# A change to a kernel

A Trainium2 kernel in raw Bass. Each change is traced through the code before it is run; then its result is given, and at the end why.

## The kernel

This version passes the check below.

~~~python
from contextlib import ExitStack
import numpy as np
import concourse.bass as bass
from concourse import mybir
P = 128
B = 512
D = 128
N_FIELDS = 26
N_SLOTS = 27
N1, N2 = 512, 256
TILES = B // P
Q = 4
G = P // Q
PAD = 32
ONEHOT = [0, 4, 7, 11, 12, 13, 15]
OH_CHUNKS = 8
OH_K = 1000 // OH_CHUNKS
GATHERED = [f for f in range(N_FIELDS) if f not in ONEHOT]
NG = len(GATHERED)
NO = len(ONEHOT)
SLOT_FIELD = [N_FIELDS] + GATHERED + ONEHOT
FULL_BANKS = (NG - 1) // 4
BANK_SLOTS = [range(4 * n + 1, 4 * n + 5) for n in range(FULL_BANKS)] + [range(4 * FULL_BANKS + 1, NG), range(NG, NG + 1)]
BANK_SLOTS = [slots for slots in BANK_SLOTS if slots]
NT = len(BANK_SLOTS)
TR_OUT = [(NT + 1) // 2, NT // 2]
DVE_CHUNKS = ((0, 1), (2, 3, 4))
SHARED = 5
SHARED_COLS = 128
ACT_COLS = (OH_CHUNKS - SHARED) * B - SHARED_COLS
WARM_UP = (4, 4)
TABLES = 2
WEIGHTS = 6 * 16
NJ = N_SLOTS - 1
SET_G = 4
SETS = G // SET_G
GRAM_BANKS = 3
RECTS = [(1, 2)] + [(j, 3) for j in range(3, N_SLOTS, 3)]
NC = 3
def rect_at(r):
    return sum(nj * (j0 + nj - 1) for j0, nj in RECTS[:r])
N_PACKED = rect_at(len(RECTS))
assert N_PACKED <= NC * P
ACT_RECTS_EARLY = [8, 7, 6]
ACT_RECTS_LATE = [5, 4]
EARLY_J = RECTS[6][0] - 1
ALU = mybir.AluOpType
ACT = mybir.ActivationFunctionType
F32 = mybir.dt.float32
F16 = mybir.dt.float16
F32R = mybir.dt.float32r
BF16 = mybir.dt.bfloat16
I32 = mybir.dt.int32
def tower(nc, dense, ids, ids_by_field, tables, w1_pairs, w1_dense, b1, w2, b2, w3, out):
    with ExitStack() as ctx:
        def sb(name, shape, dt=F32):
            return ctx.enter_context(nc.sbuf_tensor(name, shape, dt))
        def psum(name, shape):
            return ctx.enter_context(nc.psum_tensor(name, shape, F32))
        def sem(name):
            return ctx.enter_context(nc.semaphore(name))
        ids_sb = sb("ids_sb", [P, TILES, N_FIELDS], I32)
        dense_sb = sb("dense_sb", [P, TILES, D])
        rows = sb("rows", [P, TILES, NG, D])
        xt = sb("xt", [P, TILES, P, PAD])
        dense_t = sb("dense_t", [P, TILES, P])
        gram_sb = sb("gram_sb", [P, NJ, G])
        pairs = sb("pairs", [P, NJ, PAD])
        packed = sb("packed", [P, NC * P])
        pairs_t = sb("pairs_t", [P, NC, P])
        h1 = sb("h1", [P, N1 // P, P])
        h2 = sb("h2", [P, N2 // P, P])
        y_sb = sb("y_sb", [P, TILES])
        w1p_sb = sb("w1p_sb", [P, NC, N1])
        w1d_sb = sb("w1d_sb", [P, N1])
        w2_sb = sb("w2_sb", [P, N1 // P, N2])
        w3_sb = sb("w3_sb", [P, N2 // P])
        b1_sb = sb("b1_sb", [P, N1 // P])
        b2_sb = sb("b2_sb", [P, N2 // P])
        ident = sb("ident", [P, P])
        zeros = sb("zeros", [P, B], BF16)
        row_of = sb("row_of", [P, OH_CHUNKS], I32)
        field_of = sb("field_of", [NO, NO], I32)
        row_f = sb("row_f", [P, OH_CHUNKS])
        row_neg = sb("row_neg", [P, OH_CHUNKS])
        field_ids = sb("field_ids", [NO, B], I32)
        field_ids16 = sb("field_ids16", [NO, B], F16)
        select = sb("select", [NO, NO, OH_K], F16)
        distance = sb("distance", [P, ACT_COLS])
        onehot = sb("onehot", [P, 2, OH_CHUNKS, B], F32R)
        table = sb("table", [P, TABLES, OH_CHUNKS, D])
        high = sb("high", [P, 2, OH_CHUNKS, D], F32R)
        low = sb("low", [P, 2, OH_CHUNKS, D], F32R)
        tr_ps = [psum(f"tr_ps{i}", [P, 4, P]) for i in range(2)]
        gram_ps = [psum(f"gram_ps{i}", [P, 512]) for i in range(GRAM_BANKS)]
        act_ps = psum("act_ps", [P, 512])
        dve_ps = psum("dve_ps", [P, 512])
        top_ps = psum("top_ps", [P, 4, P])
        pick_ps = gram_ps[1:]
        ids_ps_dve = [dve_ps, gram_ps[0]]
        ids_ps_act = [act_ps[:], top_ps[:].rearrange("p c n -> p (c n)")]
        h1_ps = [act_ps[:, 0:P], act_ps[:, P:2 * P], dve_ps[:, 0:P], dve_ps[:, P:2 * P]]
        h1_ps_last = [act_ps[:, 0:P], tr_ps[1][:, 0, :], dve_ps[:, 0:P], tr_ps[0][:, 0, :]]
        h2_ps = [top_ps[:, 0, :], top_ps[:, 1, :]]
        h2_ps_last = [act_ps[:, 0:P], dve_ps[:, 0:P]]
        y_ps = top_ps[:, 2, 0:1]
        ids_in = sem("ids_in")
        dense_in = sem("dense_in")
        weights_in = sem("weights_in")
        field_ids_in = sem("field_ids_in")
        table_in = [sem(f"table_in{i}") for i in range(TABLES)]
        gathered = [[sem(f"gathered{t}_{n}") for n in range(NT)] for t in range(TILES)]
        zeros_ready = sem("zeros_ready")
        ident_zero = sem("ident_zero")
        ident_ready = sem("ident_ready")
        row_ready = sem("row_ready")
        pad_zero = sem("pad_zero")
        row_f_ready = sem("row_f_ready")
        row_neg_ready = sem("row_neg_ready")
        select_ready = sem("select_ready")
        ids16_ready = sem("ids16_ready")
        ids_spread = sem("ids_spread")
        distance_ready = sem("distance_ready")
        high_ready = sem("high_ready")
        onehot_dve = sem("onehot_dve")
        onehot_act = sem("onehot_act")
        low_ready = sem("low_ready")
        pick_done = sem("pick_done")
        pick_out = sem("pick_out")
        dense_ready = sem("dense_ready")
        dense_out = sem("dense_out")
        tr_ready = sem("tr_ready")
        tr_out_dve = sem("tr_out_dve")
        tr_out_act = sem("tr_out_act")
        gram_ready = sem("gram_ready")
        gram_out_dve = sem("gram_out_dve")
        gram_out_act = sem("gram_out_act")
        pairs_ready = sem("pairs_ready")
        packed_dve = sem("packed_dve")
        packed_act = sem("packed_act")
        back_ready = sem("back_ready")
        back_out_dve = sem("back_out_dve")
        back_out_act = sem("back_out_act")
        h1_ready = sem("h1_ready")
        h1_out_dve = sem("h1_out_dve")
        h1_out_act = sem("h1_out_act")
        h2_ready = sem("h2_ready")
        h2_out_dve = sem("h2_out_dve")
        h2_out_act = sem("h2_out_act")
        y_ready = sem("y_ready")
        y_out = sem("y_out")
        stored = sem("stored")
        block = ctx.enter_context(nc.Block())
        def gram_block(s, q):
            return gram_sb[PAD * q:PAD * q + NJ, :, s * SET_G:(s + 1) * SET_G]
        def gram_block_ps(s, q):
            v = gram_ps[s % GRAM_BANKS][PAD * q:PAD * q + NJ, 0:SET_G * Q * NJ].rearrange("i (g n) -> i g n", g=SET_G)
            return v[:, :, q * NJ:(q + 1) * NJ].rearrange("i g j -> i j g")
        def high_half(ap):
            v = ap.bitcast(BF16)
            return v.rearrange("p c (d h) -> p c d h", h=2)[:, :, :, 1]
        def group_order(bank, w):
            return bank[:, 0:w, :].rearrange("d s (q g) -> d g q s", q=Q)
        def tile_slots(t, n):
            slots = BANK_SLOTS[n]
            return xt[:, t, :, slots[0]:slots[-1] + 1].rearrange("d (g q) s -> d g q s", q=Q)
        def rect(r):
            j0, nj = RECTS[r]
            ni = j0 + nj - 1
            to = packed[:, rect_at(r):rect_at(r) + nj * ni].rearrange("p (j i) -> p j i", j=nj)
            return to, pairs[:, j0 - 1:j0 - 1 + nj, 0:ni]
        @block.sync
        def _(sp):
            sp.dma_start(ids_sb[:], ids.rearrange("(p t) f -> p t f", t=TILES)).then_inc(ids_in, 16)
            for o in range(NO):
                if o >= TABLES:
                    sp.wait_ge(low_ready, o - TABLES + 1)
                sp.dma_start(table[0:OH_K, o % TABLES], tables[ONEHOT[o]].rearrange("(p c) d -> p c d", c=OH_CHUNKS)
                             ).then_inc(table_in[o % TABLES], 16)
                if o == TABLES - 1:
                    sp.dma_start(dense_sb[:], dense.rearrange("(p t) d -> p t d", t=TILES)).then_inc(dense_in, 16)
                    sp.dma_start(w1p_sb[:], w1_pairs).then_inc(weights_in, 16)
                    sp.dma_start(w1d_sb[:], w1_dense).then_inc(weights_in, 16)
                    sp.dma_start(w2_sb[:], w2.rearrange("(c k) n -> k c n", k=P)).then_inc(weights_in, 16)
                    sp.dma_start(w3_sb[:], w3).then_inc(weights_in, 16)
                    sp.dma_start(b1_sb[:], b1).then_inc(weights_in, 16)
                    sp.dma_start(b2_sb[:], b2).then_inc(weights_in, 16)
            sp.wait_ge(y_out, TILES)
            sp.dma_start(out.rearrange("(p t) o -> p (t o)", t=TILES), y_sb[:]).then_inc(stored, 16)
            sp.wait_ge(stored, 16)
        @block.gpsimd
        def _(pool):
            pool.memset(ident[:], 0.0).then_inc(ident_zero, 1)
            pool.iota(field_of[:], pattern=[[OH_CHUNKS, NO]], base=0, channel_multiplier=0).then_inc(row_ready, 1)
            pool.iota(row_of[:], pattern=[[1, OH_CHUNKS]], base=0, channel_multiplier=OH_CHUNKS).then_inc(row_ready, 1)
            pool.wait_ge(ident_zero, 1)
            pool.affine_select(out=ident[:], in_=ident[:], compare_op=ALU.not_equal, fill=1.0, base=0,
                               pattern=[[-1, P]], channel_multiplier=1).then_inc(ident_ready, 1)
            pool.wait_ge(ids_in, 16)
            for t in range(TILES):
                for n in range(NT):
                    for s in BANK_SLOTS[n]:
                        f = SLOT_FIELD[s]
                        pool.indirect_dma_start(rows[:, t, s - 1, :], None, tables[f],
                                                bass.IndirectOffsetOnAxis(ids_sb[:, t, f:f + 1], 0)
                                                ).then_inc(gathered[t][n], 16)
        @block.scalar
        def _(act):
            act.dma_start(field_ids[:], ids_by_field).then_inc(field_ids_in, 16)
            def picked(o):
                act.wait_ge(pick_done, o + 1)
                act.activation(xt[:, :, :, NG + 1 + o], pick_ps[o % 2][:].rearrange("d (t p) -> d t p", t=TILES),
                               ACT.Copy).then_inc(pick_out, 1)
            def transposed(t, banks):
                for n in banks:
                    if n % 2 == 1:
                        act.wait_ge(tr_ready, t * NT + (n + 1))
                        act.activation(tile_slots(t, n), group_order(tr_ps[1], len(BANK_SLOTS[n])), ACT.Copy
                                       ).then_inc(tr_out_act, 1)
            def gram(t):
                for s in range(SETS):
                    act.wait_ge(gram_ready, t * SETS + (s + 1))
                    for q in (0, 1):
                        last = act.activation(gram_block(s, q), gram_block_ps(s, q), ACT.Copy)
                    last.then_inc(gram_out_act, 1)
            def back(n):
                act.wait_ge(back_ready, n)
                act.activation(pairs_t[:, 0:NC - 1, :].rearrange("k c p -> k (c p)"), gram_ps[0][:, 0:(NC - 1) * P],
                               ACT.Copy).then_inc(back_out_act, 1)
            def first_layer(n):
                act.wait_ge(h1_ready, n * (N1 // P))
                for m in (0, 1):
                    act.activation(h1[:, m, :], h1_ps[m], ACT.Relu, bias=b1_sb[:, m:m + 1]).then_inc(h1_out_act, 1)
            def second_layer(n):
                act.wait_ge(h2_ready, n)
                for m in (0, 1):
                    last = act.activation(h2[:, m, :], h2_ps[m], ACT.Relu, bias=b2_sb[:, m:m + 1])
                last.then_inc(h2_out_act, 1)
            def third_layer(n):
                act.wait_ge(y_ready, n)
                act.activation(y_sb[:, bass.ds(n - 1, 1)], y_ps, ACT.Copy).then_inc(y_out, 1)
            def pack(n):
                act.wait_ge(pairs_ready, 2 * n)
                for r in ACT_RECTS_EARLY:
                    act.activation(*rect(r), ACT.Copy)
                act.wait_ge(pairs_ready, 2 * n + 1)
                for r in ACT_RECTS_LATE:
                    last = act.activation(*rect(r), ACT.Copy)
                last.then_inc(packed_act, 1)
            def step(t, third):
                if third:
                    transposed(t, (0, 1))
                pack(t)
                if third:
                    second_layer(t - 1)
                back(t)
                transposed(t, (2, 3))
                if third:
                    third_layer(t - 1)
                transposed(t, range(4, NT))
                first_layer(t)
                gram(t)
            def act_part(c):
                return (0, SHARED_COLS) if c == SHARED else ((c - SHARED) * B - SHARED_COLS, 0)
            def onehots(o):
                act.wait_ge(ids_spread, o + 1)
                if o:
                    act.wait_ge(onehot_act, o)
                for c in range(SHARED, OH_CHUNKS):
                    at, cols = act_part(c)
                    last = act.activation(distance[0:OH_K, at:at + B - cols], ids_ps_act[o % 2][0:OH_K, cols:], ACT.Abs,
                                          bias=row_neg[0:OH_K, c:c + 1])
                last.then_inc(distance_ready, 1)
                if o >= 2:
                    act.wait_ge(pick_done, o - 1)
                act.wait_ge(table_in[o % TABLES], 16 * (o // TABLES + 1))
                act.activation(high[0:OH_K, o % 2], table[0:OH_K, o % TABLES], ACT.Copy).then_inc(high_ready, 1)
                act.wait_ge(distance_ready, o + 1)
                act.activation(onehot[0:OH_K, o % 2].rearrange("k c b -> k (c b)")[:, OH_CHUNKS * B - ACT_COLS:],
                               distance[0:OH_K], ACT.Relu, scale=-1.0, bias=1.0).then_inc(onehot_act, 1)
            act.wait_ge(row_f_ready, 1)
            act.activation(row_neg[:], row_f[:], ACT.Copy, scale=-1.0).then_inc(row_neg_ready, 1)
            act.wait_ge(row_neg_ready, 1)
            for o in range(NO):
                if o == NO - 1:
                    transposed(0, (0, 1))
                onehots(o)
                if o >= 1:
                    picked(o - 1)
                if o == 2:
                    act.wait_ge(dense_ready, 1)
                    act.activation(xt[:, :, :, 0].rearrange("d t (g q) -> d t g q", q=Q),
                                   tr_ps[0][:, :, :].rearrange("d t (q g) -> d t g q", q=Q), ACT.Copy)
                    act.activation(dense_t[:], tr_ps[0][:, :, :], ACT.Copy).then_inc(dense_out, 1)
            transposed(0, range(2, NT))
            act.wait_ge(zeros_ready, 1)
            act.activation(xt[:, :, :, N_SLOTS:PAD].rearrange("d t p s -> d (t p) s"),
                           zeros[:].rearrange("d (b s) -> d b s", s=1).to_broadcast([P, B, PAD - N_SLOTS]), ACT.Copy
                           ).then_inc(pad_zero, 1)
            picked(NO - 1)
            transposed(1, (0, 1))
            act.wait_ge(pairs_ready, 1)
            gram(0)
            act.wait_ge(weights_in, WEIGHTS)
            step(1, False)
            with act.Fori(2, TILES) as t:
                step(t, True)
            pack(TILES)
            second_layer(TILES - 1)
            back(TILES)
            third_layer(TILES - 1)
            for k, m in enumerate((0, 1)):
                act.wait_ge(h1_ready, (TILES - 1) * (N1 // P) + 2 * k + 1)
                act.activation(h1[:, m, :], h1_ps_last[m], ACT.Relu, bias=b1_sb[:, m:m + 1]).then_inc(h1_out_act, 1)
            act.wait_ge(h2_ready, TILES)
            act.activation(h2[:, 0, :], h2_ps_last[0], ACT.Relu, bias=b2_sb[:, 0:1]).then_inc(h2_out_act, 1)
            third_layer(TILES)
        @block.vector
        def _(dve):
            dve.memset(zeros[:], 0.0).then_inc(zeros_ready, 1)
            dve.wait_ge(row_ready, 2)
            dve.tensor_copy(row_f[:], row_of[:]).then_inc(row_f_ready, 1)
            dve.wait_ge(row_f_ready, 1)
            dve.tensor_scalar(select[:], field_of[:].rearrange("k (o p) -> k o p", p=1).to_broadcast([NO, NO, OH_K]),
                              row_f[0:NO, 0:1], None, ALU.is_equal).then_inc(select_ready, 1)
            dve.wait_ge(field_ids_in, 16)
            dve.tensor_copy(field_ids16[:], field_ids[:]).then_inc(ids16_ready, 1)
            def transposed(t, banks):
                for n in banks:
                    if n % 2 == 0:
                        dve.wait_ge(tr_ready, t * NT + (n + 1))
                        dve.tensor_copy(tile_slots(t, n), group_order(tr_ps[0], len(BANK_SLOTS[n]))
                                        ).then_inc(tr_out_dve, 1)
            for o in range(NO):
                b = o % 2
                if o == NO - 1:
                    transposed(0, (0, 1))
                dve.wait_ge(ids_spread, o + 1)
                if o >= 2:
                    dve.wait_ge(pick_done, o - 1)
                for cs in DVE_CHUNKS:
                    shape = [OH_K, len(cs), B]
                    dve.tensor_tensor(onehot[0:OH_K, b, cs[0]:cs[-1] + 1],
                                      ids_ps_dve[b][0:OH_K].rearrange("k (c b) -> k c b", c=1).to_broadcast(shape),
                                      row_f[0:OH_K, cs[0]:cs[-1] + 1].rearrange("k (c b) -> k c b", b=1
                                                                                ).to_broadcast(shape),
                                      ALU.is_equal).then_inc(onehot_dve, 1)
                dve.tensor_scalar(onehot[0:OH_K, b, SHARED, 0:SHARED_COLS], ids_ps_dve[b][0:OH_K, 0:SHARED_COLS],
                                  row_f[0:OH_K, SHARED:SHARED + 1], None, ALU.is_equal).then_inc(onehot_dve, 1)
                dve.wait_ge(high_ready, o + 1)
                dve.tensor_tensor(low[0:OH_K, b], table[0:OH_K, o % TABLES], high[0:OH_K, b].bitcast(F32),
                                  ALU.subtract).then_inc(low_ready, 1)
            dve.memset(packed[:, N_PACKED:], 0.0)
            dve.memset(gram_sb[:], 0.0).then_inc(pairs_ready, 1)
            def gram(t):
                for s in range(SETS):
                    dve.wait_ge(gram_ready, t * SETS + (s + 1))
                    for q in (2, 3):
                        last = dve.tensor_copy(gram_block(s, q), gram_block_ps(s, q))
                    last.then_inc(gram_out_dve, 1)
            def squares(n):
                dve.wait_ge(gram_out_act, n * SETS)
                dve.wait_ge(gram_out_dve, n * SETS)
                for j in (slice(EARLY_J, NJ), slice(0, EARLY_J)):
                    dve.transpose(pairs[:, j].rearrange("p j i -> p (j i)"), gram_sb[:, j].rearrange("p j g -> p (j g)")
                                  ).then_inc(pairs_ready, 1)
            def pack(n):
                dve.wait_ge(pairs_ready, 2 * n + 1)
                for r in range(len(RECTS)):
                    if r not in ACT_RECTS_EARLY + ACT_RECTS_LATE:
                        last = dve.tensor_copy(*rect(r))
                last.then_inc(packed_dve, 1)
            def back(n):
                dve.wait_ge(back_ready, n)
                dve.tensor_copy(pairs_t[:, NC - 1, :], gram_ps[1][:, 0:P]).then_inc(back_out_dve, 1)
            def first_layer(n):
                dve.wait_ge(h1_ready, n * (N1 // P))
                for m in (2, 3):
                    dve.tensor_scalar(h1[:, m, :], h1_ps[m], b1_sb[:, m:m + 1], 0.0, ALU.add, ALU.max
                                      ).then_inc(h1_out_dve, 1)
            transposed(0, range(2, NT))
            transposed(1, (0, 1))
            gram(0)
            dve.wait_ge(weights_in, WEIGHTS)
            squares(1)
            pack(1)
            back(1)
            transposed(1, range(2, NT))
            first_layer(1)
            gram(1)
            with dve.Fori(2, TILES) as t:
                squares(t)
                pack(t)
                transposed(t, (0, 1))
                back(t)
                transposed(t, range(2, NT))
                first_layer(t)
                gram(t)
            squares(TILES)
            pack(TILES)
            back(TILES)
            for k, m in enumerate((2, 3)):
                dve.wait_ge(h1_ready, (TILES - 1) * (N1 // P) + 2 * k + 2)
                dve.tensor_scalar(h1[:, m, :], h1_ps_last[m], b1_sb[:, m:m + 1], 0.0, ALU.add, ALU.max
                                  ).then_inc(h1_out_dve, 1)
            dve.wait_ge(h2_ready, TILES + 1)
            dve.tensor_scalar(h2[:, 1, :], h2_ps_last[1], b2_sb[:, 1:2], 0.0, ALU.add, ALU.max
                              ).then_inc(h2_out_dve, 1)
        @block.tensor
        def _(pe):
            def spread(o):
                for ps in (ids_ps_dve[o % 2], ids_ps_act[o % 2]):
                    last = pe.matmul(ps[0:OH_K], select[:, o, :], field_ids16[:], start=True, stop=True)
                last.then_inc(ids_spread, 1)
            def pick(o, part):
                b = o % 2
                if part == 0:
                    if o >= 2:
                        pe.wait_ge(pick_out, o - 1)
                    pe.wait_ge(high_ready, o + 1)
                    weights = high[0:OH_K, b]
                else:
                    pe.wait_ge(low_ready, o + 1)
                    weights = low[0:OH_K, b]
                for c in range(OH_CHUNKS):
                    if part == 0:
                        if c < SHARED:
                            made = [c in cs for cs in DVE_CHUNKS].index(True) + 1
                        else:
                            made = len(DVE_CHUNKS) + 1
                            pe.wait_ge(onehot_act, o + 1)
                        pe.wait_ge(onehot_dve, (len(DVE_CHUNKS) + 1) * o + made)
                    last = pe.matmul(pick_ps[b][:], weights[:, c, :], onehot[0:OH_K, b, c, :],
                                     start=(c == 0 and part == 0), stop=(c == OH_CHUNKS - 1 and part == 1))
                if part == 1:
                    last.then_inc(pick_done, 1)
            def transposes(t, banks):
                for n in banks:
                    pe.wait_ge(gathered[t][n], 16 * len(BANK_SLOTS[n]))
                    out_of = (tr_out_dve, tr_out_act)[n % 2]
                    before = t * TR_OUT[n % 2] + n // 2
                    if before:
                        pe.wait_ge(out_of, before)
                    elif n == 0:
                        pe.wait_ge(dense_out, 1)
                    for s in BANK_SLOTS[n]:
                        last = pe.transpose(tr_ps[n % 2][:, s - BANK_SLOTS[n][0], :], rows[:, t, s - 1, :], ident[:])
                    last.then_inc(tr_ready, 1)
            def gram(t):
                pe.wait_ge(tr_out_dve, (t + 1) * TR_OUT[0])
                pe.wait_ge(tr_out_act, (t + 1) * TR_OUT[1])
                for s in range(SETS):
                    if s >= GRAM_BANKS:
                        pe.wait_ge(gram_out_act, t * SETS + s - GRAM_BANKS + 1)
                        pe.wait_ge(gram_out_dve, t * SETS + s - GRAM_BANKS + 1)
                    for k in range(SET_G):
                        g = s * SET_G + k
                        group = xt[:, t, Q * g:Q * (g + 1), :]
                        weights = group.rearrange("d q i -> d (q i)")[:, 0:(Q - 1) * PAD + NJ]
                        last = pe.matmul(gram_ps[s % GRAM_BANKS][0:(Q - 1) * PAD + NJ, k * Q * NJ:(k + 1) * Q * NJ],
                                         weights, group[:, :, 1:N_SLOTS], start=True, stop=True)
                    last.then_inc(gram_ready, 1)
            def dense_part(t):
                if t:
                    pe.wait_ge(h1_out_act, 2 * t)
                    pe.wait_ge(h1_out_dve, 2 * t)
                ps = h1_banks(t)
                for m in range(N1 // P):
                    pe.matmul(ps[m], w1d_sb[:, m * P:(m + 1) * P], dense_t[:, t, :],
                              start=(m % 2 == 0 or t == TILES - 1), stop=False, skip_group_check=True)
            def back(t):
                pe.wait_ge(packed_act, t + 1)
                pe.wait_ge(packed_dve, t + 1)
                for c in range(NC):
                    last = pe.transpose(gram_ps[0][:, c * P:(c + 1) * P] if c < NC - 1 else gram_ps[1][:, 0:P],
                                        packed[:, c * P:(c + 1) * P], ident[:])
                last.then_inc(back_ready, 1)
            def h1_banks(t):
                return h1_ps_last if t == TILES - 1 else h1_ps
            def first_layer(t, parts):
                pe.wait_ge(back_out_act, t + 1)
                pe.wait_ge(back_out_dve, t + 1)
                for m in parts:
                    for c in range(NC):
                        last = pe.matmul(h1_banks(t)[m], w1p_sb[:, c, m * P:(m + 1) * P], pairs_t[:, c, :],
                                         start=False, stop=(c == NC - 1), skip_group_check=True)
                    last.then_inc(h1_ready, 1)
            def second_layer(t):
                if t:
                    pe.wait_ge(y_out, t)
                pe.wait_ge(h1_out_act, 2 * t + 2)
                pe.wait_ge(h1_out_dve, 2 * t + 2)
                for m in range(N2 // P):
                    for c in range(N1 // P):
                        last = pe.matmul(h2_ps[m], w2_sb[:, c, m * P:(m + 1) * P], h1[:, c, :],
                                         start=(c == 0), stop=(c == N1 // P - 1))
                last.then_inc(h2_ready, 1)
            def second_layer_last(t):
                for k, c in enumerate((0, 2, 1, 3)):
                    pe.wait_ge((h1_out_act, h1_out_dve)[c // 2], 2 * t + 1 + k // 2)
                    if k == 0:
                        pe.wait_ge(h1_out_dve, 2 * t + 1)
                    for m in range(N2 // P):
                        last = pe.matmul(h2_ps_last[m], w2_sb[:, c, m * P:(m + 1) * P], h1[:, c, :],
                                         start=(k == 0), stop=(k == 3))
                        if k == 3:
                            last.then_inc(h2_ready, 1)
            def third_layer(t):
                pe.wait_ge(h2_out_act, t + 1)
                if t:
                    pe.wait_ge(y_out, t)
                for c in range(N2 // P):
                    if t == TILES - 1 and c == 1:
                        pe.wait_ge(h2_out_dve, 1)
                    last = pe.matmul(y_ps, h2[:, c, :], w3_sb[:, c:c + 1], start=(c == 0),
                                     stop=(c == N2 // P - 1))
                last.then_inc(y_ready, 1)
            pe.wait_ge(zeros_ready, 1)
            for _ in range(WARM_UP[0]):
                pe.matmul(tr_ps[1][:].rearrange("p s n -> p (s n)"), zeros[:, 0:P], zeros[:], start=True, stop=True)
            pe.wait_ge(select_ready, 1)
            pe.wait_ge(ids16_ready, 1)
            spread(0)
            spread(1)
            for _ in range(WARM_UP[1]):
                pe.matmul(tr_ps[1][:].rearrange("p s n -> p (s n)"), zeros[:, 0:P], zeros[:], start=True, stop=True)
            for o in range(NO - 1):
                pick(o, 0)
                if o + 2 < NO:
                    spread(o + 2)
                pick(o, 1)
                if o == NO - 3:
                    transposes(0, (0, 1))
                if o == NO - 2:
                    transposes(0, (2, 3))
                if o == 1:
                    pe.wait_ge(ident_ready, 1)
                    pe.wait_ge(dense_in, 16)
                    for t in range(TILES):
                        last = pe.transpose(tr_ps[0][:, t, :], dense_sb[:, t, :], ident[:])
                    last.then_inc(dense_ready, 1)
            pick(NO - 1, 0)
            transposes(0, range(4, NT))
            pick(NO - 1, 1)
            transposes(1, (0, 1))
            pe.wait_ge(pad_zero, 1)
            pe.wait_ge(pick_out, NO)
            gram(0)
            for t in range(1, TILES):
                if t == 1:
                    pe.wait_ge(weights_in, WEIGHTS)
                    dense_part(0)
                    transposes(1, (2, 3))
                    back(0)
                else:
                    transposes(t, (0, 1))
                    dense_part(t - 1)
                    second_layer(t - 2)
                    back(t - 1)
                    transposes(t, (2, 3))
                    third_layer(t - 2)
                first_layer(t - 1, (0, 2))
                if t < TILES - 1:
                    transposes(t, range(4, NT))
                first_layer(t - 1, (1,))
                if t == TILES - 1:
                    transposes(t, range(4, NT))
                first_layer(t - 1, (3,))
                gram(t)
            second_layer(TILES - 2)
            dense_part(TILES - 1)
            back(TILES - 1)
            third_layer(TILES - 2)
            first_layer(TILES - 1, (0, 2, 1, 3))
            second_layer_last(TILES - 1)
            third_layer(TILES - 1)
def pair_row(i, j):
    a, b = sorted((SLOT_FIELD[i], SLOT_FIELD[j]))
    return a * (2 * N_SLOTS - a - 1) // 2 + (b - a - 1)
def kernel(**inputs):
    import concourse.bacc as bacc
    from concourse.bass_utils import run_bass_kernel_spmd as run
    a = {k: np.ascontiguousarray(v) for k, v in inputs.items()}
    w1 = a["W_top1"]
    n_pairs = N_SLOTS * (N_SLOTS - 1) // 2
    w1_pairs = np.zeros((P, NC, N1), w1.dtype)
    for r, (j0, nj) in enumerate(RECTS):
        for j in range(j0, j0 + nj):
            for i in range(j):
                c, k = divmod(rect_at(r) + (j - j0) * (j0 + nj - 1) + i, P)
                w1_pairs[k, c] = w1[pair_row(i, j)]
    laid = {
        "dense": a["r_dense_x"],
        "ids": a["ids"],
        "ids_by_field": np.ascontiguousarray(
            a["ids"].reshape(Q, G, TILES, N_FIELDS).transpose(3, 2, 1, 0).reshape(N_FIELDS, B)[ONEHOT]),
        "w1_pairs": w1_pairs,
        "w1_dense": np.ascontiguousarray(w1[n_pairs:]),
        "b1": np.ascontiguousarray(a["b_top1"].reshape(N1 // P, P).T),
        "w2": a["W_top2"],
        "b2": np.ascontiguousarray(a["b_top2"].reshape(N2 // P, P).T),
        "w3": np.ascontiguousarray(a["W_top3"].reshape(N2 // P, P).T),
    }
    for f in range(N_FIELDS):
        laid[f"table{f}"] = a[f"tbl_{f}"]
    nc = bacc.Bacc("TRN2", target_bir_lowering=False, num_devices=1)
    ap = {k: nc.dram_tensor(k, v.shape, mybir.dt.from_np(v.dtype), kind="ExternalInput").ap() for k, v in laid.items()}
    out = nc.dram_tensor("y", (B, 1), F32, kind="ExternalOutput").ap()
    tower(nc, ap["dense"], ap["ids"], ap["ids_by_field"], [ap[f"table{f}"] for f in range(N_FIELDS)],
          ap["w1_pairs"], ap["w1_dense"], ap["b1"], ap["w2"], ap["b2"], ap["w3"], out)
    return run(nc, [laid], core_ids=[0]).results[0]["y"]
~~~

## The check

Each version is built for the chip and then run in the instruction-level simulator with its race detector on. The run must end, and the outputs must be finite and agree with the reference within bounds. A version can fail by a data race, a semaphore race, a deadlock, NaN or inf, wrong values, a read of memory that it has not written, or a refusal by the build. The simulator fills memory that was never written with NaN and refuses most reads of bytes that still belong to an earlier tile.

## Change 1, to the kernel above

~~~diff
--- before.py
+++ after.py
@@ -15,7 +15,8 @@
 ONEHOT = [0, 4, 7, 11, 12, 13, 15]
 OH_CHUNKS = 8
 OH_K = 1000 // OH_CHUNKS
-GATHERED = [f for f in range(N_FIELDS) if f not in ONEHOT]
+LATE = 17
+GATHERED = [LATE] + [f for f in range(N_FIELDS) if f not in ONEHOT + [LATE]]
 NG = len(GATHERED)
 NO = len(ONEHOT)
 SLOT_FIELD = [N_FIELDS] + GATHERED + ONEHOT
@@ -28,7 +29,7 @@
 SHARED = 5
 SHARED_COLS = 128
 ACT_COLS = (OH_CHUNKS - SHARED) * B - SHARED_COLS
-WARM_UP = (4, 4)
+WARM_UP = (6, 8)
 TABLES = 2
 WEIGHTS = 6 * 16
 NJ = N_SLOTS - 1
@@ -80,12 +81,12 @@
         ident = sb("ident", [P, P])
         zeros = sb("zeros", [P, B], BF16)
         row_of = sb("row_of", [P, OH_CHUNKS], I32)
-        field_of = sb("field_of", [NO, NO], I32)
+        field_of = sb("field_of", [NO + 1, NO + 1], I32)
         row_f = sb("row_f", [P, OH_CHUNKS])
         row_neg = sb("row_neg", [P, OH_CHUNKS])
-        field_ids = sb("field_ids", [NO, B], I32)
-        field_ids16 = sb("field_ids16", [NO, B], F16)
-        select = sb("select", [NO, NO, OH_K], F16)
+        field_ids = sb("field_ids", [NO + 1, B], I32)
+        field_ids16 = sb("field_ids16", [NO + 1, B], F16)
+        select = sb("select", [NO + 1, NO + 1, OH_K], F16)
         distance = sb("distance", [P, ACT_COLS])
         onehot = sb("onehot", [P, 2, OH_CHUNKS, B], F32R)
         table = sb("table", [P, TABLES, OH_CHUNKS, D])
@@ -101,6 +102,8 @@
         ids_ps_act = [act_ps[:], top_ps[:].rearrange("p c n -> p (c n)")]
         h1_ps = [act_ps[:, 0:P], act_ps[:, P:2 * P], dve_ps[:, 0:P], dve_ps[:, P:2 * P]]
         h1_ps_last = [act_ps[:, 0:P], tr_ps[1][:, 0, :], dve_ps[:, 0:P], tr_ps[0][:, 0, :]]
+        late_ids_ps = top_ps[:, 0, :]
+        late_ps = top_ps[:, 3, :]
         h2_ps = [top_ps[:, 0, :], top_ps[:, 1, :]]
         h2_ps_last = [act_ps[:, 0:P], dve_ps[:, 0:P]]
         y_ps = top_ps[:, 2, 0:1]
@@ -127,6 +130,8 @@
         low_ready = sem("low_ready")
         pick_done = sem("pick_done")
         pick_out = sem("pick_out")
+        late_onehot = sem("late_onehot")
+        late_out = sem("late_out")
         dense_ready = sem("dense_ready")
         dense_out = sem("dense_out")
         tr_ready = sem("tr_ready")
@@ -151,6 +156,8 @@
         y_out = sem("y_out")
         stored = sem("stored")
         block = ctx.enter_context(nc.Block())
+        def rows_by_dma(t, n):
+            return [s for s in BANK_SLOTS[n] if not (t == TILES - 1 and SLOT_FIELD[s] == LATE)]
         def gram_block(s, q):
             return gram_sb[PAD * q:PAD * q + NJ, :, s * SET_G:(s + 1) * SET_G]
         def gram_block_ps(s, q):
@@ -172,10 +179,10 @@
         @block.sync
         def _(sp):
             sp.dma_start(ids_sb[:], ids.rearrange("(p t) f -> p t f", t=TILES)).then_inc(ids_in, 16)
-            for o in range(NO):
+            for o, f in enumerate(ONEHOT + [LATE]):
                 if o >= TABLES:
                     sp.wait_ge(low_ready, o - TABLES + 1)
-                sp.dma_start(table[0:OH_K, o % TABLES], tables[ONEHOT[o]].rearrange("(p c) d -> p c d", c=OH_CHUNKS)
+                sp.dma_start(table[0:OH_K, o % TABLES], tables[f].rearrange("(p c) d -> p c d", c=OH_CHUNKS)
                              ).then_inc(table_in[o % TABLES], 16)
                 if o == TABLES - 1:
                     sp.dma_start(dense_sb[:], dense.rearrange("(p t) d -> p t d", t=TILES)).then_inc(dense_in, 16)
@@ -191,7 +198,7 @@
         @block.gpsimd
         def _(pool):
             pool.memset(ident[:], 0.0).then_inc(ident_zero, 1)
-            pool.iota(field_of[:], pattern=[[OH_CHUNKS, NO]], base=0, channel_multiplier=0).then_inc(row_ready, 1)
+            pool.iota(field_of[:], pattern=[[OH_CHUNKS, NO + 1]], base=0, channel_multiplier=0).then_inc(row_ready, 1)
             pool.iota(row_of[:], pattern=[[1, OH_CHUNKS]], base=0, channel_multiplier=OH_CHUNKS).then_inc(row_ready, 1)
             pool.wait_ge(ident_zero, 1)
             pool.affine_select(out=ident[:], in_=ident[:], compare_op=ALU.not_equal, fill=1.0, base=0,
@@ -199,7 +206,7 @@
             pool.wait_ge(ids_in, 16)
             for t in range(TILES):
                 for n in range(NT):
-                    for s in BANK_SLOTS[n]:
+                    for s in rows_by_dma(t, n):
                         f = SLOT_FIELD[s]
                         pool.indirect_dma_start(rows[:, t, s - 1, :], None, tables[f],
                                                 bass.IndirectOffsetOnAxis(ids_sb[:, t, f:f + 1], 0)
@@ -217,12 +224,18 @@
                         act.wait_ge(tr_ready, t * NT + (n + 1))
                         act.activation(tile_slots(t, n), group_order(tr_ps[1], len(BANK_SLOTS[n])), ACT.Copy
                                        ).then_inc(tr_out_act, 1)
-            def gram(t):
-                for s in range(SETS):
+            def gram(t, sets=range(SETS)):
+                for s in sets:
                     act.wait_ge(gram_ready, t * SETS + (s + 1))
                     for q in (0, 1):
                         last = act.activation(gram_block(s, q), gram_block_ps(s, q), ACT.Copy)
                     last.then_inc(gram_out_act, 1)
+            def split_late(half):
+                if half == 0:
+                    act.wait_ge(pick_done, NO - 1)
+                    act.wait_ge(table_in[NO % TABLES], 16 * (NO // TABLES + 1))
+                c = slice(half * (OH_CHUNKS // 2), (half + 1) * (OH_CHUNKS // 2))
+                act.activation(high[0:OH_K, NO % 2, c], table[0:OH_K, NO % TABLES, c], ACT.Copy).then_inc(high_ready, 1)
             def back(n):
                 act.wait_ge(back_ready, n)
                 act.activation(pairs_t[:, 0:NC - 1, :].rearrange("k c p -> k (c p)"), gram_ps[0][:, 0:(NC - 1) * P],
@@ -255,6 +268,10 @@
                     second_layer(t - 1)
                 back(t)
                 transposed(t, (2, 3))
+                if not third:
+                    act.wait_ge(pick_done, NO + 1)
+                    act.activation(rows[:, TILES - 1, SLOT_FIELD.index(LATE) - 1, :], late_ps, ACT.Copy
+                                   ).then_inc(late_out, 1)
                 if third:
                     third_layer(t - 1)
                 transposed(t, range(4, NT))
@@ -280,6 +297,10 @@
                                distance[0:OH_K], ACT.Relu, scale=-1.0, bias=1.0).then_inc(onehot_act, 1)
             act.wait_ge(row_f_ready, 1)
             act.activation(row_neg[:], row_f[:], ACT.Copy, scale=-1.0).then_inc(row_neg_ready, 1)
+            act.wait_ge(zeros_ready, 1)
+            act.activation(xt[:, :, :, N_SLOTS:PAD].rearrange("d t p s -> d (t p) s"),
+                           zeros[:].rearrange("d (b s) -> d b s", s=1).to_broadcast([P, B, PAD - N_SLOTS]), ACT.Copy
+                           ).then_inc(pad_zero, 1)
             act.wait_ge(row_neg_ready, 1)
             for o in range(NO):
                 if o == NO - 1:
@@ -293,14 +314,13 @@
                                    tr_ps[0][:, :, :].rearrange("d t (q g) -> d t g q", q=Q), ACT.Copy)
                     act.activation(dense_t[:], tr_ps[0][:, :, :], ACT.Copy).then_inc(dense_out, 1)
             transposed(0, range(2, NT))
-            act.wait_ge(zeros_ready, 1)
-            act.activation(xt[:, :, :, N_SLOTS:PAD].rearrange("d t p s -> d (t p) s"),
-                           zeros[:].rearrange("d (b s) -> d b s", s=1).to_broadcast([P, B, PAD - N_SLOTS]), ACT.Copy
-                           ).then_inc(pad_zero, 1)
             picked(NO - 1)
             transposed(1, (0, 1))
             act.wait_ge(pairs_ready, 1)
-            gram(0)
+            for s in range(SETS):
+                gram(0, (s,))
+                if s in (0, 1):
+                    split_late(s)
             act.wait_ge(weights_in, WEIGHTS)
             step(1, False)
             with act.Fori(2, TILES) as t:
@@ -321,8 +341,8 @@
             dve.wait_ge(row_ready, 2)
             dve.tensor_copy(row_f[:], row_of[:]).then_inc(row_f_ready, 1)
             dve.wait_ge(row_f_ready, 1)
-            dve.tensor_scalar(select[:], field_of[:].rearrange("k (o p) -> k o p", p=1).to_broadcast([NO, NO, OH_K]),
-                              row_f[0:NO, 0:1], None, ALU.is_equal).then_inc(select_ready, 1)
+            dve.tensor_scalar(select[:], field_of[:].rearrange("k (o p) -> k o p", p=1).to_broadcast([NO + 1, NO + 1, OH_K]),
+                              row_f[0:NO + 1, 0:1], None, ALU.is_equal).then_inc(select_ready, 1)
             dve.wait_ge(field_ids_in, 16)
             dve.tensor_copy(field_ids16[:], field_ids[:]).then_inc(ids16_ready, 1)
             def transposed(t, banks):
@@ -350,14 +370,27 @@
                 dve.wait_ge(high_ready, o + 1)
                 dve.tensor_tensor(low[0:OH_K, b], table[0:OH_K, o % TABLES], high[0:OH_K, b].bitcast(F32),
                                   ALU.subtract).then_inc(low_ready, 1)
-            dve.memset(packed[:, N_PACKED:], 0.0)
-            dve.memset(gram_sb[:], 0.0).then_inc(pairs_ready, 1)
-            def gram(t):
-                for s in range(SETS):
+            def gram(t, sets=range(SETS)):
+                for s in sets:
                     dve.wait_ge(gram_ready, t * SETS + (s + 1))
                     for q in (2, 3):
                         last = dve.tensor_copy(gram_block(s, q), gram_block_ps(s, q))
                     last.then_inc(gram_out_dve, 1)
+            def onehot_late(half):
+                c0, n = half * (OH_CHUNKS // 2), OH_CHUNKS // 2
+                if half == 0:
+                    dve.wait_ge(ids_spread, NO + 1)
+                    dve.wait_ge(pick_done, NO - 1)
+                dve.tensor_tensor(onehot[0:OH_K, NO % 2, c0:c0 + n, 0:P],
+                                  late_ids_ps[0:OH_K].rearrange("k (c b) -> k c b", c=1).to_broadcast([OH_K, n, P]),
+                                  row_f[0:OH_K, c0:c0 + n].rearrange("k (c b) -> k c b", b=1
+                                                                     ).to_broadcast([OH_K, n, P]),
+                                  ALU.is_equal).then_inc(late_onehot, 1)
+            def rest_late(half):
+                dve.wait_ge(high_ready, NO + half + 1)
+                c = slice(half * (OH_CHUNKS // 2), (half + 1) * (OH_CHUNKS // 2))
+                dve.tensor_tensor(low[0:OH_K, NO % 2, c], table[0:OH_K, NO % TABLES, c],
+                                  high[0:OH_K, NO % 2, c].bitcast(F32), ALU.subtract).then_inc(low_ready, 1)
             def squares(n):
                 dve.wait_ge(gram_out_act, n * SETS)
                 dve.wait_ge(gram_out_dve, n * SETS)
@@ -379,8 +412,16 @@
                     dve.tensor_scalar(h1[:, m, :], h1_ps[m], b1_sb[:, m:m + 1], 0.0, ALU.add, ALU.max
                                       ).then_inc(h1_out_dve, 1)
             transposed(0, range(2, NT))
+            dve.memset(packed[:, N_PACKED:], 0.0)
+            dve.memset(gram_sb[:], 0.0).then_inc(pairs_ready, 1)
             transposed(1, (0, 1))
-            gram(0)
+            dve.wait_ge(pairs_ready, 1)
+            for s in range(SETS):
+                gram(0, (s,))
+                if s in (1, 2):
+                    onehot_late(s - 1)
+                elif s in (3, 4):
+                    rest_late(s - 3)
             dve.wait_ge(weights_in, WEIGHTS)
             squares(1)
             pack(1)
@@ -434,9 +475,23 @@
                                      start=(c == 0 and part == 0), stop=(c == OH_CHUNKS - 1 and part == 1))
                 if part == 1:
                     last.then_inc(pick_done, 1)
+            def pick_late(part):
+                if part == 0:
+                    pe.wait_ge(late_onehot, 2)
+                    pe.wait_ge(high_ready, NO + 2)
+                else:
+                    pe.wait_ge(low_ready, NO + 2)
+                values = (high, low)[part]
+                for c in range(OH_CHUNKS):
+                    last = pe.matmul(late_ps, onehot[0:OH_K, NO % 2, c, 0:P], values[0:OH_K, NO % 2, c, :],
+                                     start=(c == 0 and part == 0), stop=(c == OH_CHUNKS - 1 and part == 1))
+                if part == 1:
+                    last.then_inc(pick_done, 1)
             def transposes(t, banks):
                 for n in banks:
-                    pe.wait_ge(gathered[t][n], 16 * len(BANK_SLOTS[n]))
+                    pe.wait_ge(gathered[t][n], 16 * len(rows_by_dma(t, n)))
+                    if t == TILES - 1 and SLOT_FIELD.index(LATE) in BANK_SLOTS[n]:
+                        pe.wait_ge(late_out, 1)
                     out_of = (tr_out_dve, tr_out_act)[n % 2]
                     before = t * TR_OUT[n % 2] + n // 2
                     if before:
@@ -521,9 +576,9 @@
             pe.wait_ge(select_ready, 1)
             pe.wait_ge(ids16_ready, 1)
             spread(0)
-            spread(1)
             for _ in range(WARM_UP[1]):
                 pe.matmul(tr_ps[1][:].rearrange("p s n -> p (s n)"), zeros[:, 0:P], zeros[:], start=True, stop=True)
+            spread(1)
             for o in range(NO - 1):
                 pick(o, 0)
                 if o + 2 < NO:
@@ -543,6 +598,8 @@
             transposes(0, range(4, NT))
             pick(NO - 1, 1)
             transposes(1, (0, 1))
+            pe.matmul(late_ids_ps[0:OH_K], select[:, NO, :], field_ids16[:, (TILES - 1) * P:], start=True, stop=True
+                      ).then_inc(ids_spread, 1)
             pe.wait_ge(pad_zero, 1)
             pe.wait_ge(pick_out, NO)
             gram(0)
@@ -551,10 +608,14 @@
                     pe.wait_ge(weights_in, WEIGHTS)
                     dense_part(0)
                     transposes(1, (2, 3))
+                    pick_late(0)
                     back(0)
+                    pick_late(1)
                 else:
                     transposes(t, (0, 1))
                     dense_part(t - 1)
+                    if t == 2:
+                        pe.wait_ge(late_out, 1)
                     second_layer(t - 2)
                     back(t - 1)
                     transposes(t, (2, 3))
@@ -592,8 +653,9 @@
     laid = {
         "dense": a["r_dense_x"],
         "ids": a["ids"],
-        "ids_by_field": np.ascontiguousarray(
-            a["ids"].reshape(Q, G, TILES, N_FIELDS).transpose(3, 2, 1, 0).reshape(N_FIELDS, B)[ONEHOT]),
+        "ids_by_field": np.concatenate([
+            a["ids"].reshape(Q, G, TILES, N_FIELDS).transpose(3, 2, 1, 0).reshape(N_FIELDS, B)[ONEHOT],
+            a["ids"].reshape(P, TILES, N_FIELDS).transpose(2, 1, 0).reshape(N_FIELDS, B)[[LATE]]]),
         "w1_pairs": w1_pairs,
         "w1_dense": np.ascontiguousarray(w1[n_pairs:]),
         "b1": np.ascontiguousarray(a["b_top1"].reshape(N1 // P, P).T),
~~~

### Trace

1. The hunks in order.
- `GATHERED` begins with field 17, giving slot 1, bank 0. `WARM_UP` becomes (6, 8).
- `field_of`, `field_ids`, `field_ids16`, `select` grow from 7 to 8.
- `late_ids_ps` is `top_ps[:, 0, :]`; `late_ps` is `top_ps[:, 3, :]`. New semaphores are `late_onehot` and `late_out`.
- `rows_by_dma` drops slot 1 at t=3. SP loads an eighth table, and Pool skips one gather.
- ACT gains `split_late`, a copy of `late_ps` into `rows`, and an earlier pad write.
- DVE moves two memsets and gains `onehot_late` and `rest_late`.
- PE gains `pick_late`, a late spread, waits on `late_out`, and a later `spread(1)`.
- The host adds one row to `ids_by_field`.

2. Constants. NG stays 19 and NO 7. Banks are slots 1-4, 5-8, 9-12, 13-16, 17-18 and 19, so NT=6 and TR_OUT=[3,3]. `SLOT_FIELD.index(17)` is 1, so the late row lands in `rows[:, 3, 0, :]`. `pair_row` reads `SLOT_FIELD`, so the W1 layout follows the new order. SBUF sums to about 203,800 bytes per partition, against the roughly 208 KiB usable that the Trainium skill gives in "SBUF — State Buffer". It fits with some 9,000 bytes spare.

3. Selector. `field_of` column 7 holds 56 and `row_f[7, 0]` is 8*7=56, so `select[:, 7, :]` has ones in row 7 only. The late spread takes a stationary operand of [8,125] and a moving one of [8,128] into `top_ps[0:125, 0, :]`. Is the column order right? The host row is `reshape(P, TILES, F).transpose(2,1,0)`, so index 3*128+p is sample 4p+3, which is the sample `rows[p, 3]` stands for. The fields in `ONEHOT` keep their (t, g, q) order. The concatenation is [8,512], matching `field_ids`.

4. Table slot. At o=7 SP waits `low_ready >= 6` and writes `table[0:125, 1]`. The last user of that slot was o=5, whose low subtraction makes `low_ready` 6 and comes after its high copy. `table_in[1]` reaches 64 after o=1,3,5,7, and ACT waits 16*(7//2+1)=64. Does table 17 have 1000 rows? `"(p c) d -> p c d"` with c=8 must give 125 partitions; the table shapes are not printed, so this remains unproved.

5. Reuse of buffer 1 of `high`, `low` and `onehot`. Its last reader is pick(5), and `pick_done` 6 says that is finished. ACT waits 6 in `split_late(0)`; DVE waits 6 in `onehot_late(0)`, ahead of `rest_late`. ACT's old chunks 5-7 of that one-hot were written before pick(5) through `onehot_act` 6. No overwrite precedes a read.

6. Counts. `high_ready` is 7 after the loop, then 8 and 9. DVE waits 8 and 9; PE waits 9. `low_ready` goes 7, 8, 9 and `pick_late(1)` waits 9. `late_onehot` reaches 2. `ids_spread` reaches 8, the value DVE awaits. `pick_done` reaches 8, which ACT awaits in `step(1, False)`. Each of these semaphores is raised by one engine only.

7. The `top_ps` bank. Before the late spread, its last content was spread(5), read by ACT's `Abs`; PE waited `onehot_act` 6 inside pick(5), after that read. Could PE write the bank while DVE reads `late_ids_ps`? `pick_late(0)` first waits `late_onehot` 2, so both DVE reads are done. After `pick_late(1)`, ACT reads `late_ps`; PE meanwhile uses `act_ps`, `dve_ps`, the `tr_ps` and `gram_ps` banks. The next `top_ps` write is `second_layer(0)` at t=2, behind `pe.wait_ge(late_out, 1)`. The bank-collision danger stated under "PSUM — Partial Sum Buffer" in the Trainium skill is shut out.

8. Accumulation. `pick_late` begins with start=True at c=0 of part 0 and continues after `back(0)`. That back writes `gram_ps[0]` and `gram_ps[1]`; nothing clears the written-bits of `top_ps` in between. The product is onehot.T [128,125] times values [125,128], giving sample rows by D as `rows` needs. High plus low restores the fp32 table value. Both operands are F32R and written under that type.

9. Operand legality. `onehot_late` has one PSUM input, [125,1,128] broadcast to [125,4,128], and one SBUF input; all start at partition 0. `rest_late` reads two SBUF tensors from partition 0. `split_late` copies [125,4,128].

10. Deadlock by hand. SETS is 8. PE issues the late spread, then waits `pad_zero` and `pick_out` 7, both met by earlier ACT work, then gram(0). ACT drains set 0, does `split_late(0)`, drains set 1, does `split_late(1)`; its waits look only at past PE work and a table load that needs `low_ready` 6. DVE after set 1 needs `ids_spread` 8, already issued; after sets 3 and 4 it needs `high_ready` 8 and 9, which ACT issues after sets 0 and 1. PE then reaches `pick_late(0)`, `back(0)`, `pick_late(1)`. `back(0)` needs packing, which follows DVE's `squares(1)` and needs nothing from `pick_late`. ACT passes `back(1)`, then `transposed(1, (2, 3))`, whose PE side preceded `pick_late(0)`, then awaits `pick_done` 8. PE gives that before asking for `back_out`. No cycle appears.

11. Final tile gather. `transposes(3, (0, 1))` waits 16*3=48 on `gathered[3][0]`; Pool issues three gathers there. It also waits `late_out` 1, so ACT's write of `rows[:, 3, 0, :]` comes first.

12. Moved blocks. The pad write now waits `zeros_ready` earlier and touches only slots 27-31, still announced by `pad_zero` before gram(0). The memset of `gram_sb` comes after `transposed(0, ...)` and raises `pairs_ready` to 1; ACT waits 1, and DVE now waits 1 itself before its gram copies. Later `pairs_ready` values of 2 and 3 for n=1 are unchanged. The `packed` tail memset precedes `packed_dve` on the same in-order queue. `spread(1)` after the warm-up uses `gram_ps[0]` and `top_ps`, while the warm-up uses `tr_ps[1]`, which is not read until real transposes overwrite it.

13. Weighing. The riskiest new access is ACT's read of `late_ps` in the bank that the second layer rewrites; `pe.wait_ge(late_out, 1)` at t == 2 closes it. The unprinted row count of table 17 is the one open point, and it would show as a build refusal. The forecast is a pass.

Verdict before the run: it passes the check (chance of passing: 90 in 100).

### Result

The version passed the check.

## Why change 1 passed

A near version failed with a data race:

~~~text
RaceCondition: Single-core race (core 0)
WRITE(gram_sb) without proper synchronization with prior op WRITE(gram_sb) which is DVE instruction #37, but this WRITE is only synchronized with DVE instructions through #35.
Prior Instruction I-683 : DVE Memset out=[dt.float32@gram_sb_set:[[832, 128], [1, 832]]] mode=Const constant=0  update:S[pairs_ready]++1
Current Instruction I-687 : DVE TensorCopy wait:S[gram_ready]>=1 out=[dt.float32@gram_sb_set+53248:[[832, 26], [32, 26], [1, 4]]] in=[dt.float32@gram_ps0_set+32820:[[512, 26], [1, 26], [104, 4]]] 
~~~

From that version to this one:

~~~diff
--- before.py
+++ after.py
@@ -416,4 +416,5 @@
             dve.memset(gram_sb[:], 0.0).then_inc(pairs_ready, 1)
             transposed(1, (0, 1))
+            dve.wait_ge(pairs_ready, 1)
             for s in range(SETS):
                 gram(0, (s,))
~~~

The tightest place is the clearing of `gram_sb`. In the earlier kernel `dve.memset(gram_sb[:], 0.0)` stands before `transposed(0, range(2, NT))`. PE's `gram(0)` waits `tr_out_dve` 3, and the third increment comes from a DVE copy issued after that memset, so `gram_ready` 1 also implied a finished clear.

Change 1 puts the memset after those copies. The next DVE increment, from `transposed(1, (0, 1))`, raises `tr_out_dve` to 4, which `gram(0)` does not await. `gram_ready` 1 then covers DVE work only up to the copy before the two memsets. The near version's message says so: the TensorCopy is synchronized "through #35", while the memset is #37. Its offset 53248 is 64 × 832, partition 64, hence q=2, DVE's first copy of set 0.

`dve.wait_ge(pairs_ready, 1)` restores the order, since the memset itself raises `pairs_ready`. ACT's copies into `gram_sb` have their own `act.wait_ge(pairs_ready, 1)`.

The deciding rule, that a DVE write over an earlier DVE write needs a wait covering it, comes from the message.

On a chip. No chip run of this version is shown, and a pass in the simulator leaves that open.

The trace in hindsight. The forecast was right. Step 12 holds the deciding fact, "DVE now waits 1 itself before its gram copies". It does not say why the wait became necessary: the move took the memset out of what `tr_out_dve` 3 covers. Step 13 ranked the `late_ps` read as riskiest instead; `late_out` does close that one. The SBUF sum recounts to 203,808 bytes, the `table_in[1]` total to 64 and the last-tile gather wait to 48. Step 4 left the row count of table 17 open because the shapes are not printed; the pass settles it. The pass also settles, for the simulator, the wait cycle checked in step 10.

To carry over. When a clear is moved later on its engine, recount which increment the consumer's semaphore chain actually waits for. If that increment now precedes the clear, the later writes on the same engine need a wait that covers the clear, such as one on the clear's own semaphore or on the increment of a later copy on that engine, or an explicit drain.
